# First version of a two-layer GNN forward pass: windowed one-hot scatter in PSUM, indirect gathers, runtime-selected fast and slow edge passes, hand-placed semaphores

A Trainium2 kernel in raw Bass, reviewed for correctness before it was run.

## The reference

~~~python
import numpy as np
import jax
import jax.numpy as jnp
def _softmax(x, axis=-1):
    return jax.nn.softmax(x, axis=axis)
def _gelu(x):
    return jax.nn.gelu(x, approximate=True)
def _silu(x):
    return jax.nn.silu(x)
def _sigmoid(x):
    return jax.nn.sigmoid(x)
def _layernorm(x, axis=-1, eps=1e-05):
    m = jnp.mean(x, axis=axis, keepdims=True)
    v = jnp.var(x, axis=axis, keepdims=True)
    return (x - m) / jnp.sqrt(v + eps)
def _scatter_add(tgt, idx, src, axis=0):
    return tgt.at[idx].add(src)
def _segment_sum(src, seg, n):
    return jax.ops.segment_sum(src, seg, n)
kernel_name = 'mk_gnn_preln_d2_gnn_r8_8cc54d'
def setup_inputs(seed: int=0):
    np.random.seed(seed)
    _w = jnp.asarray
    def _rec_inputs():
        import jax
        import jax.numpy as jnp
        _gk = jax.random.key(seed)
        x = -0.000202 + 1 * jax.random.normal(jax.random.fold_in(_gk, 1), (12500, 64), jnp.float32)
        _s = jax.random.randint(jax.random.fold_in(_gk, 2), (100000,), 0, 12500, jnp.int32)
        _d = jax.random.randint(jax.random.fold_in(_gk, 3), (100000,), 0, 12500, jnp.int32)
        _loop = jnp.arange(12500, dtype=jnp.int32)
        src = jnp.concatenate([_s, _d, _loop])
        dst = jnp.concatenate([_d, _s, _loop])
        _o = jnp.argsort(dst, stable=True)
        src = src[_o]
        dst = dst[_o]
        edge_attr_64 = -8.16379e-05 + 0.999858 * jax.random.normal(jax.random.fold_in(_gk, 12), (212500, 64), jnp.float32)
        return (x, src, dst, edge_attr_64)
    x, src, dst, edge_attr_64 = _rec_inputs()
    def _L0_gnn_setup():
        import jax, jax.numpy as jnp
        import numpy as np
        N_NODES = 12500
        N_EDGES = 200000
        EMB = 64
        BN_EPS = 1e-05
        key = jax.random.key(seed)
        ks = jax.random.split(key, 8)
        node_feats = jax.random.normal(ks[0], (N_NODES, EMB), dtype=jnp.float32)
        edge_feats = jax.random.normal(ks[1], (N_EDGES, EMB), dtype=jnp.float32)
        src = jax.random.randint(ks[2], (N_EDGES,), 0, N_NODES, dtype=jnp.int32)
        dst = jax.random.randint(ks[3], (N_EDGES,), 0, N_NODES, dtype=jnp.int32)
        lim1 = 1.0 / np.sqrt(EMB)
        lim2 = 1.0 / np.sqrt(2 * EMB)
        W1 = jax.random.uniform(ks[4], (EMB, 2 * EMB), minval=-lim1, maxval=lim1, dtype=jnp.float32)
        b1 = jax.random.uniform(ks[5], (2 * EMB,), minval=-lim1, maxval=lim1, dtype=jnp.float32)
        W2 = jax.random.uniform(ks[6], (2 * EMB, EMB), minval=-lim2, maxval=lim2, dtype=jnp.float32)
        b2 = jax.random.uniform(ks[7], (EMB,), minval=-lim2, maxval=lim2, dtype=jnp.float32)
        bn_gamma = jnp.ones((EMB,), dtype=jnp.float32)
        bn_beta = jnp.zeros((EMB,), dtype=jnp.float32)
        return {'node_feats': node_feats, 'edge_feats': edge_feats, 'src': src, 'dst': dst, 'W1': W1, 'b1': b1, 'W2': W2, 'b2': b2, 'bn_gamma': bn_gamma, 'bn_beta': bn_beta}
    _L0_gnn_all = _L0_gnn_setup()
    _L0_gnn_in = {k: v for k, v in _L0_gnn_all.items() if k in ('W1', 'b1', 'W2', 'b2', 'bn_gamma', 'bn_beta')}
    del _L0_gnn_all
    def _L1_gnn_setup():
        import jax, jax.numpy as jnp
        import numpy as np
        N = 12500
        E = 200000
        IN_C = 64
        HID_C = 64
        OUT_C = 64
        GW = 0.8
        EPS = 1e-05
        def _gcn_conv(x, W, b, src, dst, enorm, n):
            xw = x @ W
            msg = xw[src] * enorm[:, None]
            out = jax.ops.segment_sum(msg, dst, num_segments=n)
            return out + b
        key = jax.random.key(seed)
        ks = jax.random.split(key, 8)
        node_features = jax.random.normal(ks[0], (N, IN_C), dtype=jnp.float32)
        edges = jax.random.randint(ks[1], (2, E), 0, N, dtype=jnp.int64)
        s1 = 1.0 / np.sqrt(IN_C)
        s2 = 1.0 / np.sqrt(HID_C)
        W1 = jax.random.uniform(ks[2], (IN_C, HID_C), jnp.float32, -s1, s1)
        b1 = jnp.zeros((HID_C,), jnp.float32)
        W2 = jax.random.uniform(ks[3], (HID_C, OUT_C), jnp.float32, -s2, s2)
        b2 = jnp.zeros((OUT_C,), jnp.float32)
        ln_w = jnp.ones((1,), jnp.float32)
        ln_b = jnp.zeros((1,), jnp.float32)
        return {'node_features': node_features, 'edges': edges, 'W1': W1, 'b1': b1, 'W2': W2, 'b2': b2, 'ln_w': ln_w, 'ln_b': ln_b}
    _L1_gnn_all = _L1_gnn_setup()
    _L1_gnn_in = {k: v for k, v in _L1_gnn_all.items() if k in ('W1', 'b1', 'W2', 'b2', 'ln_w', 'ln_b')}
    del _L1_gnn_all
    return {'x': x, 'src': src, 'dst': dst, 'edge_attr_64': edge_attr_64, 'L0_gnn_W1': _L0_gnn_in['W1'], 'L0_gnn_b1': _L0_gnn_in['b1'], 'L0_gnn_W2': _L0_gnn_in['W2'], 'L0_gnn_b2': _L0_gnn_in['b2'], 'L0_gnn_bn_gamma': _L0_gnn_in['bn_gamma'], 'L0_gnn_bn_beta': _L0_gnn_in['bn_beta'], 'L1_gnn_W1': _L1_gnn_in['W1'], 'L1_gnn_b1': _L1_gnn_in['b1'], 'L1_gnn_W2': _L1_gnn_in['W2'], 'L1_gnn_b2': _L1_gnn_in['b2'], 'L1_gnn_ln_w': _L1_gnn_in['ln_w'], 'L1_gnn_ln_b': _L1_gnn_in['ln_b']}
def reference(x, src, dst, edge_attr_64, L0_gnn_W1, L0_gnn_b1, L0_gnn_W2, L0_gnn_b2, L0_gnn_bn_gamma, L0_gnn_bn_beta, L1_gnn_W1, L1_gnn_b1, L1_gnn_W2, L1_gnn_b2, L1_gnn_ln_w, L1_gnn_ln_b):
    import jax
    import jax.numpy as jnp
    def _L0_gnn_ref(node_feats, edge_feats, src, dst, W1, b1, W2, b2, bn_gamma, bn_beta):
        import jax, jax.numpy as jnp
        import numpy as np
        N_NODES = 12500
        N_EDGES = 200000
        EMB = 64
        BN_EPS = 1e-05
        n_nodes = node_feats.shape[0]
        msg = node_feats[src] + edge_feats
        agg = jax.ops.segment_sum(msg, dst, num_segments=n_nodes)
        h = jax.nn.relu(agg @ W1 + b1) @ W2 + b2
        mean = jnp.mean(h, axis=0)
        var = jnp.mean(jnp.square(h - mean), axis=0)
        h = (h - mean) * jax.lax.rsqrt(var + BN_EPS) * bn_gamma + bn_beta
        return h
    def _L1_gnn_ref(node_features, edges, W1, b1, W2, b2, ln_w, ln_b):
        import jax, jax.numpy as jnp
        import numpy as np
        N = 12500
        E = 200000
        IN_C = 64
        HID_C = 64
        OUT_C = 64
        GW = 0.8
        EPS = 1e-05
        def _gcn_conv(x, W, b, src, dst, enorm, n):
            xw = x @ W
            msg = xw[src] * enorm[:, None]
            out = jax.ops.segment_sum(msg, dst, num_segments=n)
            return out + b
        n = node_features.shape[0]
        loops = jnp.arange(n, dtype=edges.dtype)
        src = jnp.concatenate([edges[0], loops])
        dst = jnp.concatenate([edges[1], loops])
        deg = jax.ops.segment_sum(jnp.ones_like(dst, dtype=node_features.dtype), dst, num_segments=n)
        dis = jnp.where(deg > 0, jax.lax.rsqrt(deg), 0.0)
        enorm = dis[src] * dis[dst]
        h = jax.nn.relu(_gcn_conv(node_features, W1, b1, src, dst, enorm, n))
        x = GW * h + (1.0 - GW) * h
        x = jax.nn.relu(_gcn_conv(x, W2, b2, src, dst, enorm, n))
        mean = jnp.mean(x)
        var = jnp.mean((x - mean) ** 2)
        x = (x - mean) * jax.lax.rsqrt(var + EPS) * ln_w + ln_b
        return x
    edge_index = jnp.stack([src, dst])
    h = jnp.maximum(_layernorm(x, axis=-1), 0.0)
    x = x + _L0_gnn_ref(h, edge_attr_64, src, dst, L0_gnn_W1, L0_gnn_b1, L0_gnn_W2, L0_gnn_b2, L0_gnn_bn_gamma, L0_gnn_bn_beta)
    h = jnp.maximum(_layernorm(x, axis=-1), 0.0)
    x = x + _L1_gnn_ref(h, edge_index, L1_gnn_W1, L1_gnn_b1, L1_gnn_W2, L1_gnn_b2, L1_gnn_ln_w, L1_gnn_ln_b)
    return x
_drawn_inputs = setup_inputs
def setup_inputs(seed=0):
    import zlib
    import numpy as np
    out = dict(_drawn_inputs(seed))
    spreads = {'L0_gnn_bn_gamma': (1.0, 0.2),
     'L0_gnn_bn_beta': (0.0, 0.1),
     'L1_gnn_b1': (0.0, 0.1),
     'L1_gnn_b2': (0.0, 0.1)}
    factors = {'L0_gnn_b1': 6.486, 'L0_gnn_b2': 8.0}
    for name, (base, spread) in spreads.items():
        noise = np.random.default_rng([zlib.crc32(name.encode()), seed]).standard_normal(out[name].shape)
        drawn = base * np.exp(spread * noise) if base else spread * noise
        out[name] = jnp.asarray(drawn.astype(out[name].dtype))
    for name, factor in factors.items():
        out[name] = (out[name] * factor).astype(out[name].dtype)
    return out
~~~

## The kernel

A first version; none has passed the check yet.

The kernel computes a pre-LayerNorm GIN-style layer followed by a two-convolution GCN layer. It keeps node data in SBUF as 125 partitions by 100 nodes and the aggregate transposed in `acc`. Sorted edges are taken 1280 at a time: source rows are gathered from a DRAM table, a one-hot matrix over a 128-node window is built on VectorE, and TensorE reduces the group into PSUM before it is added to `acc` at a runtime offset. A flag computed from `dst` selects a general slow pass if any group is wider than the window. All ordering is by explicit semaphores, with six gather slots, three one-hot buffers and three PSUM accumulators.

~~~python
from contextlib import ExitStack
import concourse.bass as bass
from concourse import mybir
ALU = mybir.AluOpType
ACT = mybir.ActivationFunctionType
F32 = mybir.dt.float32
I32 = mybir.dt.int32
X = mybir.AxisListType.X
ds = bass.ds
P = 128
F = 64
HID = 128
PN = 125
W = 128
NT = 10
NSLOT = 6
NS = 3
NPS = 3
EPS = 1e-05
GW = 0.8
class Sem:
    def __init__(self, handle):
        self.h = handle
        self.n = 0
    def inc(self, ins, by=1):
        ins.then_inc(self.h, by)
        self.n += by
        return (self.h, self.n)
def kernel_body(nc, x, src, dst, edge, W01, b01, W02, b02, gamma, beta,
                          W11, b11, W12, b12, ln_w, ln_b, out):
    N = x.shape[0]
    E = src.shape[0]
    J = N // PN
    G = E // (P * NT)
    R = E - G * P * NT
    assert N == J * PN and 1 < R <= P
    NG = G + 1
    JF = J * F
    pe, act, dve, pool, sp = nc.tensor, nc.scalar, nc.vector, nc.gpsimd, nc.sync
    def wait(eng, *points):
        for h, n in points:
            eng.wait_ge(h, n)
    with ExitStack() as ctx:
        def sb(name, shape, dt=F32):
            return ctx.enter_context(nc.sbuf_tensor(name, shape, dt))
        def sem(name):
            return Sem(ctx.enter_context(nc.semaphore(name)))
        def dram(name, shape):
            return nc.dram_tensor(name, shape, F32, kind="Internal").ap()
        tables = [dram(f"table{k}", [N, F]) for k in range(3)]
        deg_dram = dram("deg_dram", [1, N])
        acc = sb("acc", [P, N + W])
        big = sb("big", [P, max(N, NSLOT * 2 * NT * F + NS * NT * W)])
        X1 = sb("X1", [P, JF])
        H = sb("H", [P, JF])
        C = sb("C", [P, JF])
        srcT = sb("srcT", [P, NT, G], I32)
        relT = sb("relT", [P, NT, G])
        src_l = sb("src_l", [P, 1], I32)
        dst_l = sb("dst_l", [P, 1], I32)
        dstb_l = sb("dstb_l", [P, 1], I32)
        rel_l = sb("rel_l", [P, 3])
        base = sb("base", [1, NG], I32)
        iota_i = sb("iota_i", [P, W], I32)
        iota = sb("iota", [P, W])
        rowid = sb("rowid", [P, 1], I32)
        rowf = sb("rowf", [P, 1])
        ident = sb("ident", [P, P])
        ones = sb("ones", [P, P])
        w01 = sb("w01", [F, HID])
        w02 = sb("w02", [HID, F])
        w11 = sb("w11", [F, F])
        w12 = sb("w12", [F, F])
        w12a = sb("w12a", [F, F])
        w12b = sb("w12b", [F, F])
        b01c = sb("b01c", [HID, 1])
        rows = sb("rows", [P, 5, F])
        lnwb = sb("lnwb", [P, 2])
        mean = sb("mean", [P, J])
        var = sb("var", [P, J])
        dis = sb("dis", [P, J])
        st = sb("st", [P, 4, F])
        sc = sb("sc", [P, 8])
        epst = sb("epst", [P, 1])
        mm = sb("mm", [P, 16])
        flag = sb("flag", [1, 1], I32)
        g_src = sb("g_src", [P, NT], I32)
        g_dst = sb("g_dst", [P, NT], I32)
        g_cur = sb("g_cur", [P, NT])
        ps_g = [ctx.enter_context(nc.psum_tensor(f"ps_g{i}", [P, 512], F32)) for i in range(NPS)]
        ps_t = [ctx.enter_context(nc.psum_tensor(f"ps_t{i}", [P, 512], F32)) for i in range(2)]
        ps_h = [ctx.enter_context(nc.psum_tensor(f"ps_h{i}", [P, 512], F32)) for i in range(2)]
        ps_s = ctx.enter_context(nc.psum_tensor("ps_s", [P, 512], F32))
        def gbuf(k):
            return big[:, k * NT * F:(k + 1) * NT * F].rearrange("p (t f) -> p t f", f=F)
        def ebuf(k):
            return gbuf(NSLOT + k)
        def sbuf(k):
            o = NSLOT * 2 * NT * F + k * NT * W
            return big[:, o:o + NT * W].rearrange("p (t w) -> p t w", w=W)
        s_c = sem("s_c")
        s_in = [sem(f"s_in{i}") for i in range(6)]
        s_v = sem("s_v")
        s_a = sem("s_a")
        s_p = sem("s_p")
        s_k = sem("s_k")
        s_tab = sem("s_tab")
        s_deg = sem("s_deg")
        s_out = sem("s_out")
        s_gat = [sem(f"s_gat{i}") for i in range(NSLOT)]
        s_edg = [sem(f"s_edg{i}") for i in range(NSLOT)]
        s_S = sem("s_S")
        s_mm = sem("s_mm")
        s_add = sem("s_add")
        s_pass = sem("s_pass")
        t_src = sem("t_src")
        t_dst = sem("t_dst")
        t_edg = sem("t_edg")
        t_gat = sem("t_gat")
        t_gd = sem("t_gd")
        t_cur = sem("t_cur")
        t_S = sem("t_S")
        t_mm = sem("t_mm")
        t_add = sem("t_add")
        t_end = sem("t_end")
        def V(ins):
            p = s_v.inc(ins)
            wait(dve, p)
            return p
        edge_g = edge[0:G * P * NT, :].rearrange("(g p t) f -> g p t f", p=P, t=NT)
        edge_r = edge[G * P * NT:E, :]
        src_g = src[0:G * P * NT].rearrange("(g p t) -> g p t", p=P, t=NT)
        dst_g = dst[0:G * P * NT].rearrange("(g p t) -> g p t", p=P, t=NT)
        src_r = src[G * P * NT:E].rearrange("(p a) -> p a", a=1)
        dst_r = dst[G * P * NT:E].rearrange("(p a) -> p a", a=1)
        blocks = [(b, min(P, G - b)) for b in range(0, G, P)]
        NB = len(blocks)
        EG = P * NT
        def raw(k, b, r):
            return acc[0:r, (k * NB + b) * EG:(k * NB + b + 1) * EG]
        xv = x.rearrange("(p j) f -> p (j f)", p=PN)
        for k, a in ((0, dst), (1, src)):
            for b, (g0, r) in enumerate(blocks):
                rows_d = a[g0 * EG:(g0 + r) * EG].rearrange("(g e) -> g e", e=EG)
                p_raw = s_in[k].inc(sp.dma_start(raw(k, b, r).bitcast(I32), rows_d), 16)
            if k == 0:
                p_dst = p_raw
            else:
                p_src = p_raw
        NCH = 4
        JC = J // NCH if J % NCH == 0 else J
        NCH = J // JC
        p_x = []
        for c in range(NCH):
            s = s_in[2] if c == 0 else sem(f"s_x{c}")
            p_x.append(s.inc(act.dma_start(X1[0:PN, c * JC * F:(c + 1) * JC * F],
                                           xv[:, c * JC * F:(c + 1) * JC * F]), 16))
        s_in[3].inc(sp.dma_start(base[0:1, 0:G], dst[0:G * EG].rearrange("(g e) -> e g", e=EG)[0:1, :],
                                allow_slow_non_contiguous=True), 16)
        s_in[3].inc(sp.dma_start(base[0:1, G:NG], dst[G * EG:G * EG + 1].rearrange("(a b) -> a b", a=1)), 16)
        s_in[3].inc(sp.dma_start(src_l[0:R, :], src_r), 16)
        s_in[3].inc(sp.dma_start(dst_l[0:R, :], dst_r), 16)
        p_small = s_in[3].inc(sp.dma_start(
            dstb_l[0:R, :], dst[G * EG:G * EG + 1].rearrange("(a b) -> a b", a=1).broadcast_to([R, 1])), 16)
        for t, a in ((w01, W01), (w02, W02), (w11, W11), (w12, W12)):
            s_in[4].inc(sp.dma_start(t[:, :], a), 16)
        s_in[4].inc(sp.dma_start(b01c[:, :], b01.rearrange("(a b) -> a b", b=1)), 16)
        for i, a in enumerate((b02, gamma, beta, b11, b12)):
            s_in[4].inc(sp.dma_start(rows[:, i, :], a.rearrange("(a b) -> a b", a=1).broadcast_to([P, F])), 16)
        for i, a in enumerate((ln_w, ln_b)):
            p_w = s_in[4].inc(sp.dma_start(lnwb[:, i:i + 1], a.rearrange("(a b) -> a b", a=1).broadcast_to([P, 1])), 16)
        p_i0 = s_k.inc(pool.iota(iota_i[:, :], pattern=[[1, W]], base=0, channel_multiplier=0))
        p_i1 = s_k.inc(pool.iota(rowid[:, :], pattern=[[0, 1]], base=0, channel_multiplier=1))
        wait(dve, p_i1)
        V(dve.tensor_copy(iota[:, :], iota_i[:, :]))
        V(dve.tensor_copy(rowf[:, :], rowid[:, :]))
        p_id = V(dve.tensor_scalar(ident[:, :], iota[:, 0:P], rowf[:, 0:1], None, ALU.is_equal))
        V(dve.memset(epst[:, :], EPS))
        V(dve.memset(mm[:, :], 0.0))
        p_ones = V(dve.memset(ones[:, :], 1.0))
        relf = [big[0:r, b * EG:(b + 1) * EG] for b, (g0, r) in enumerate(blocks)]
        srcf = [big[0:r, (NB + b) * EG:(NB + b + 1) * EG] for b, (g0, r) in enumerate(blocks)]
        wait(dve, p_dst)
        for b, (g0, r) in enumerate(blocks):
            V(dve.tensor_copy(relf[b], raw(0, b, r).bitcast(I32)))
            V(dve.tensor_copy(mm[0:r, 15:16], relf[b][:, 0:1]))
            V(dve.tensor_scalar(relf[b], relf[b], mm[0:r, 15:16], None, ALU.subtract))
            V(dve.tensor_reduce(mm[0:r, 4 * b:4 * b + 1], relf[b], X, ALU.max))
            V(dve.tensor_reduce(mm[0:r, 4 * b + 1:4 * b + 2], relf[b], X, ALU.min))
        wait(dve, p_src)
        for b, (g0, r) in enumerate(blocks):
            p_raw2 = V(dve.tensor_copy(srcf[b], raw(1, b, r).bitcast(I32)))
        wait(dve, p_small)
        V(dve.tensor_copy(rel_l[0:R, 0:1], dst_l[0:R, :]))
        V(dve.tensor_copy(rel_l[0:R, 1:2], dstb_l[0:R, :]))
        V(dve.tensor_tensor(rel_l[0:R, 2:3], rel_l[0:R, 0:1], rel_l[0:R, 1:2], ALU.subtract))
        V(dve.tensor_copy(mm[0:R, 12:13], rel_l[0:R, 2:3]))
        V(dve.tensor_copy(mm[0:R, 13:14], rel_l[0:R, 2:3]))
        V(dve.tensor_reduce(mm[:, 14:15], mm[:, 0:14], X, ALU.max))
        V(dve.tensor_reduce(mm[:, 15:16], mm[:, 0:14], X, ALU.min))
        V(dve.tensor_scalar(mm[:, 0:1], mm[:, 14:15], float(W - 1), None, ALU.is_gt))
        V(dve.tensor_scalar(mm[:, 1:2], mm[:, 15:16], 0.0, None, ALU.is_lt))
        p_f = V(dve.tensor_tensor(mm[:, 2:3], mm[:, 0:1], mm[:, 1:2], ALU.add))
        tq = []
        k = 0
        free = {}
        nt_b = 512 // G if G < 512 else 1
        nt_b = min(nt_b, NT)
        for what, mats in (("src", srcf), ("rel", relf)):
            for t0 in range(0, NT, nt_b):
                n = min(nt_b, NT - t0)
                pt = ps_t[k % 2]
                wait(pe, p_raw2, p_id, *([free[k - 2]] if k >= 2 else []))
                for i in range(n):
                    for b, (g0, r) in enumerate(blocks):
                        last = pe.transpose(pt[:, i * G + g0:i * G + g0 + r],
                                            mats[b][:, t0 + i:EG:NT], ident[0:r, 0:r])
                p_t = s_p.inc(last)
                wait(dve, p_t)
                tgt = srcT if what == "src" else relT
                free[k] = V(dve.tensor_copy(tgt[:, t0:t0 + n, :],
                                            pt[:, 0:n * G].rearrange("p (t g) -> p t g", g=G)))
                k += 1
            if what == "src":
                p_srcT = free[k - 1]
        p_relT = free[k - 1]
        wait(pe, p_f, p_ones)
        p_fs = s_p.inc(pe.matmul(ps_s[0:1, 0:1], mm[:, 2:3], ones[:, 0:1], start=True, stop=True))
        wait(dve, p_fs)
        V(dve.tensor_scalar(mm[0:1, 3:4], ps_s[0:1, 0:1], 0.0, None, ALU.is_gt))
        p_flag = V(dve.tensor_copy(flag[:, :], mm[0:1, 3:4]))
        wait(dve, p_t)
        p_zero = V(dve.memset(acc[:, :], 0.0))
        engines = [pe, dve, pool, sp]
        for eng in engines:
            wait(eng, p_flag)
        fv = nc.values_load(flag[0:1, 0:1], engines=[e.engine for e in engines], min_val=0, max_val=1)
        def bc_f(t, j0, j1):
            return t[0:PN, j0:j1].rearrange("p (j a) -> p j a", a=1).broadcast_to([PN, j1 - j0, F])
        def v3(t, j0, j1):
            return t[0:PN, j0 * F:j1 * F].rearrange("p (j f) -> p j f", f=F)
        def norm_table(k, ready, scale):
            done = []
            for c in range(NCH):
                j0, j1 = c * JC, (c + 1) * JC
                wait(dve, ready[c])
                V(dve.tensor_reduce(mean[0:PN, j0:j1], v3(X1, j0, j1), X, ALU.add))
                V(dve.tensor_scalar(mean[0:PN, j0:j1], mean[0:PN, j0:j1], 1.0 / F, None, ALU.mult))
                p = V(dve.tensor_tensor(v3(H, j0, j1), v3(X1, j0, j1), bc_f(mean, j0, j1), ALU.subtract))
                wait(act, p)
                p = s_a.inc(act.activation(C[0:PN, j0 * F:j1 * F], H[0:PN, j0 * F:j1 * F], ACT.Square))
                wait(dve, p)
                p = V(dve.tensor_reduce(var[0:PN, j0:j1], v3(C, j0, j1), X, ALU.add))
                wait(act, p)
                p = s_a.inc(act.activation(var[0:PN, j0:j1], var[0:PN, j0:j1], ACT.Sqrt,
                                           bias=epst[0:PN, 0:1], scale=1.0 / F))
                wait(dve, p)
                V(dve.reciprocal(var[0:PN, j0:j1], var[0:PN, j0:j1]))
                if scale is not None:
                    V(dve.tensor_tensor(var[0:PN, j0:j1], var[0:PN, j0:j1], scale[0:PN, j0:j1], ALU.mult))
                p = V(dve.scalar_tensor_tensor(out=v3(H, j0, j1), in0=v3(H, j0, j1), scalar=0.0,
                                               in1=bc_f(var, j0, j1), op0=ALU.max, op1=ALU.mult))
                wait(sp, p)
                done.append(p)
                s_tab.inc(sp.dma_start(tables[k].rearrange("(p j) f -> p (j f)", p=PN)[:, j0 * F:j1 * F],
                                       H[0:PN, j0 * F:j1 * F]), 16)
            return done
        turn = [0]
        fast_engines = [pe, dve, pool, sp]
        point = {}
        def edge_matmuls(ps, t, parts, S, gb, eb, first, stop):
            if eb is not None:
                pe.matmul(ps[0:F, 0:W], eb[0:parts, t, :], S[0:parts, t, :], start=first, stop=False)
                pe.matmul(ps[F:F + 1, 0:W], ones[0:parts, 0:1], S[0:parts, t, :], start=first, stop=stop)
            return pe.matmul(ps[0:F, 0:W], gb[0:parts, t, :], S[0:parts, t, :],
                             start=first and eb is None, stop=stop)
        def fast_pass(k, acc_ready):
            rows_a = F + 1 if k == 0 else F
            tab = (s_tab.h, s_tab.n)
            wait(pool, p_srcT, p_small, tab)
            wait(pe, p_ones)
            wait(dve, acc_ready)
            pend = None
            def add(pend):
                g, n = pend
                wait(dve, point["mm", n])
                if n > 0:
                    wait(dve, point["add", n - 1])
                b = dve.value_load(base[0:1, g:g + 1], min_val=0, max_val=N - 1)
                win = acc[0:rows_a, ds(b, W)]
                point["add", n] = s_add.inc(dve.tensor_tensor(win, win, ps_g[n % NPS][0:rows_a, 0:W], ALU.add))
            for g in range(NG):
                n = turn[0]
                turn[0] += 1
                slot = n % NSLOT
                parts, nt = (P, NT) if g < G else (R, 1)
                if n >= NSLOT:
                    wait(pool, point["mm", n - NSLOT])
                    if k == 0:
                        wait(sp, point["mm", n - NSLOT])
                for t in range(nt):
                    idx = srcT[:, t, g:g + 1] if g < G else src_l[0:R, 0:1]
                    point["gat", n] = s_gat[slot].inc(pool.indirect_dma_start(
                        out=gbuf(slot)[0:parts, t, :], out_offset=None, in_=tables[k],
                        in_offset=bass.IndirectOffsetOnAxis(ap=idx, axis=0)), 16)
                if k == 0:
                    if g == 0:
                        wait(sp, p_t)
                    if g < G:
                        d = sp.dma_start(ebuf(slot), edge_g[g])
                    else:
                        d = sp.dma_start(ebuf(slot)[0:R, 0, :], edge_r)
                    point["edg", n] = s_edg[slot].inc(d, 16)
                if n >= NS:
                    wait(dve, point["mm", n - NS])
                if g < G:
                    rel = relT[:, :, g:g + 1].broadcast_to([P, NT, W])
                    it = iota[:, :].rearrange("p (a w) -> p a w", a=1).broadcast_to([P, NT, W])
                    ins = dve.tensor_tensor(sbuf(n % NS), rel, it, ALU.is_equal)
                else:
                    ins = dve.tensor_scalar(sbuf(n % NS)[0:R, 0, :], iota[0:R, :], rel_l[0:R, 2:3], None, ALU.is_equal)
                point["S", n] = s_S.inc(ins)
                wait(pe, point["S", n], point["gat", n])
                if k == 0:
                    wait(pe, point["edg", n])
                if n >= NPS:
                    wait(pe, point["add", n - NPS])
                for t in range(nt):
                    last = edge_matmuls(ps_g[n % NPS], t, parts, sbuf(n % NS), gbuf(slot),
                                        ebuf(slot) if k == 0 else None, t == 0, t == nt - 1)
                point["mm", n] = s_mm.inc(last)
                if pend is not None:
                    add(pend)
                pend = (g, n)
            add(pend)
            wait(dve, point["add", pend[1]])
        def take(eng, s, n=1):
            eng.wait_ge(s.h, n)
            eng.sem_clear(s.h)
        def slow_group(k, g, parts, nt):
            rows_a = F + 1 if k == 0 else F
            if parts == P:
                a, b = src_g[ds(g, 1)], dst_g[ds(g, 1)]
                a, b = (v.rearrange("a p t -> (a p) t") for v in (a, b))
                e = edge_g[ds(g, 1)].rearrange("a p t f -> (a p) t f")
            else:
                a, b = src_r, dst_r
                e = edge_r.rearrange("p (t f) -> p t f", t=1)
            sp.dma_start(g_src[0:parts, 0:nt], a).then_inc(t_src.h, 16)
            sp.dma_start(g_dst[0:parts, 0:nt], b).then_inc(t_dst.h, 16)
            if k == 0:
                sp.dma_start(ebuf(0)[0:parts, 0:nt, :], e).then_inc(t_edg.h, 16)
            take(pool, t_src, 16)
            for t in range(nt):
                pool.indirect_dma_start(
                    out=gbuf(0)[0:parts, t, :], out_offset=None, in_=tables[k],
                    in_offset=bass.IndirectOffsetOnAxis(ap=g_src[0:parts, t:t + 1], axis=0)).then_inc(t_gat.h, 16)
            pool.wait_ge(t_gat.h, 16 * nt)
            pool.dma_reset(range(t_gat.h.num, t_gat.h.num + 1))
            pool.sem_clear(t_gat.h)
            pool.sem_inc(t_gd.h, 1)
            take(dve, t_dst, 16)
            dve.tensor_copy(g_cur[0:parts, 0:nt], g_dst[0:parts, 0:nt]).then_inc(t_cur.h, 1)
            take(dve, t_cur)
            take(pe, t_gd)
            if k == 0:
                take(pe, t_edg, 16)
            with nc.Fori(0, (N + W - 1) // W, 1, engines=[pe.engine, dve.engine]) as w:
                cur = g_cur[0:parts, 0:nt].rearrange("p (t a) -> p t a", a=1).broadcast_to([parts, nt, W])
                it = iota[0:parts, :].rearrange("p (a w) -> p a w", a=1).broadcast_to([parts, nt, W])
                dve.tensor_tensor(sbuf(0)[0:parts, 0:nt, :], cur, it, ALU.is_equal).then_inc(t_S.h, 1)
                take(pe, t_S)
                for t in range(nt):
                    last = edge_matmuls(ps_g[0], t, parts, sbuf(0), gbuf(0),
                                        ebuf(0) if k == 0 else None, t == 0, t == nt - 1)
                last.then_inc(t_mm.h, 1)
                take(dve, t_mm)
                dve.tensor_scalar(g_cur[0:parts, 0:nt], g_cur[0:parts, 0:nt], float(W), None,
                                  ALU.subtract).then_inc(t_cur.h, 1)
                win = acc[0:rows_a, ds(w * W, W)]
                dve.tensor_tensor(win, win, ps_g[0][0:rows_a, 0:W], ALU.add).then_inc(t_add.h, 1)
                take(dve, t_add)
                take(dve, t_cur)
            dve.sem_inc(t_end.h, 1)
            take(sp, t_end)
        def slow_pass(k, acc_ready):
            wait(pool, (s_tab.h, s_tab.n))
            wait(sp, p_t)
            wait(pe, p_ones)
            wait(dve, acc_ready)
            with nc.Fori(0, G, 1, engines=[e.engine for e in engines]) as g:
                slow_group(k, g, P, NT)
            slow_group(k, None, R, 1)
        def run_pass(k, acc_ready):
            with nc.If(fv):
                slow_pass(k, acc_ready)
            with nc.Else():
                fast_pass(k, acc_ready)
            p = s_pass.inc(dve.memset(sc[0:1, 7:8], 0.0))
            wait(dve, p)
            return p
        norm_table(0, p_x, None)
        p_acc = run_pass(0, p_zero)
        wait(sp, p_acc)
        p_d = s_deg.inc(sp.dma_start(deg_dram, acc[F:F + 1, 0:N]), 16)
        wait(sp, p_d)
        p_deg = s_deg.inc(sp.dma_start(dis[0:PN, :], deg_dram.rearrange("a (p j) -> (a p) j", p=PN)), 16)
        wait(dve, p_deg)
        p = V(dve.tensor_scalar(dis[0:PN, :], dis[0:PN, :], 1.0, None, ALU.add))
        wait(act, p)
        p = s_a.inc(act.activation(dis[0:PN, :], dis[0:PN, :], ACT.Sqrt))
        wait(dve, p)
        V(dve.reciprocal(dis[0:PN, :], dis[0:PN, :]))
        hidT = big
        CW = 500 if N % 500 == 0 else 250
        p_mh = {}
        p_hid = {}
        wait(pe, p_w, p_acc)
        wait(act, p_w)
        for c in range(N // CW):
            if c >= 2:
                wait(pe, p_hid[c - 2])
            p_mh[c] = s_p.inc(pe.matmul(ps_h[c % 2][:, 0:CW], w01[:, :], acc[0:F, c * CW:(c + 1) * CW],
                                        start=True, stop=True))
            wait(act, p_mh[c])
            p_hid[c] = s_a.inc(act.activation(hidT[:, c * CW:(c + 1) * CW], ps_h[c % 2][:, 0:CW], ACT.Relu,
                                              bias=b01c[:, 0:1]))
        wait(pe, p_hid[c])
        def by_node(featT, K, wt, use):
            freed = {}
            for c, j0 in enumerate(range(0, J, 8)):
                j1 = min(J, j0 + 8)
                ps = ps_t[c % 2]
                if c >= 2:
                    wait(pe, freed[c - 2])
                for j in range(j0, j1):
                    last = pe.matmul(ps[0:PN, (j - j0) * F:(j - j0 + 1) * F],
                                     featT[0:K, j:j + (PN - 1) * J + 1:J], wt[:, :], start=True, stop=True)
                p = s_p.inc(last)
                wait(dve, p)
                freed[c] = use(j0, j1, ps[0:PN, 0:(j1 - j0) * F].rearrange("p (j f) -> p j f", f=F))
            return p
        def bc_row(t, n):
            return t.rearrange("p (a f) -> p a f", a=1).broadcast_to([PN, n, F])
        wait(dve, p_w)
        by_node(hidT, HID, w02, lambda j0, j1, ps: V(dve.tensor_tensor(
            v3(C, j0, j1), ps, bc_row(rows[0:PN, 0, :], j1 - j0), ALU.add)))
        def node_sum(dst_ap, col):
            n = col.shape[1]
            wait(pe, (s_v.h, s_v.n))
            p = s_p.inc(pe.matmul(ps_s[0:PN, 0:n], ones[0:PN, 0:PN], col, start=True, stop=True))
            wait(dve, p)
            return p
        cf = C[0:PN, :].rearrange("p (j f) -> p f j", f=F)
        V(dve.tensor_reduce(st[0:PN, 0, :], cf, X, ALU.add))
        node_sum(None, st[0:PN, 0, :])
        V(dve.tensor_scalar(st[0:PN, 0, :], ps_s[0:PN, 0:F], 1.0 / N, None, ALU.mult))
        p = V(dve.tensor_tensor(v3(C, 0, J), v3(C, 0, J), bc_row(st[0:PN, 0, :], J), ALU.subtract))
        wait(act, p)
        p = s_a.inc(act.activation(H[0:PN, :], C[0:PN, :], ACT.Square))
        wait(dve, p)
        V(dve.tensor_reduce(st[0:PN, 1, :], H[0:PN, :].rearrange("p (j f) -> p f j", f=F), X, ALU.add))
        node_sum(None, st[0:PN, 1, :])
        p = V(dve.tensor_scalar(st[0:PN, 2, :], ps_s[0:PN, 0:F], 1.0 / N, None, ALU.mult))
        wait(act, p)
        p = s_a.inc(act.activation(st[0:PN, 2, :], st[0:PN, 2, :], ACT.Sqrt, bias=epst[0:PN, 0:1]))
        wait(dve, p)
        V(dve.reciprocal(st[0:PN, 2, :], st[0:PN, 2, :]))
        V(dve.tensor_tensor(st[0:PN, 2, :], st[0:PN, 2, :], rows[0:PN, 1, :], ALU.mult))
        p_x1 = []
        for c in range(NCH):
            j0, j1 = c * JC, (c + 1) * JC
            V(dve.tensor_tensor(v3(C, j0, j1), v3(C, j0, j1), bc_row(st[0:PN, 2, :], JC), ALU.mult))
            V(dve.tensor_tensor(v3(C, j0, j1), v3(C, j0, j1), bc_row(rows[0:PN, 2, :], JC), ALU.add))
            p_x1.append(V(dve.tensor_tensor(v3(X1, j0, j1), v3(X1, j0, j1), v3(C, j0, j1), ALU.add)))
        def self_loops(ready):
            freed = {}
            accv = acc[0:F, 0:N].rearrange("f (p j) -> f j p", j=J)
            for c, j0 in enumerate(range(0, J, 4)):
                j1 = min(J, j0 + 4)
                wait(pe, ready)
                if c >= 2:
                    wait(pe, freed[c - 2])
                for j in range(j0, j1):
                    last = pe.transpose(ps_h[c % 2][0:F, (j - j0) * PN:(j - j0 + 1) * PN],
                                        H[0:PN, j * F:(j + 1) * F], ident[0:PN, 0:PN])
                p = s_p.inc(last)
                wait(act, p)
                freed[c] = s_a.inc(act.copy(accv[:, j0:j1, :], ps_h[c % 2][0:F, 0:(j1 - j0) * PN]
                                            .rearrange("f (j p) -> f j p", p=PN)))
            return freed[c]
        V(dve.tensor_scalar(w12a[:, :], w12[:, :], GW, None, ALU.mult))
        p_w12 = V(dve.scalar_tensor_tensor(out=w12b[:, :], in0=w12[:, :], scalar=1.0 - GW, in1=w12a[:, :],
                                           op0=ALU.mult, op1=ALU.add))
        wait(pe, p_w12)
        done = norm_table(1, p_x1, dis)
        p_acc = run_pass(1, self_loops(done[-1]))
        wait(pe, p_acc)
        def conv(bias, last_op):
            def use(j0, j1, ps):
                V(dve.tensor_tensor(v3(C, j0, j1), ps, bc_f(dis, j0, j1), ALU.mult))
                V(dve.tensor_tensor(v3(C, j0, j1), v3(C, j0, j1), bc_row(rows[0:PN, bias, :], j1 - j0), ALU.add))
                return last_op(j0, j1)
            return use
        by_node(acc, F, w11, conv(3, lambda j0, j1: V(dve.scalar_tensor_tensor(
            out=v3(H, j0, j1), in0=v3(C, j0, j1), scalar=0.0, in1=bc_f(dis, j0, j1),
            op0=ALU.max, op1=ALU.mult))))
        p_h = (s_v.h, s_v.n)
        wait(sp, p_h)
        s_tab.inc(sp.dma_start(tables[2].rearrange("(p j) f -> p (j f)", p=PN), H[0:PN, :]), 16)
        p_acc = run_pass(2, self_loops(p_h))
        wait(pe, p_acc)
        by_node(acc, F, w12b, conv(4, lambda j0, j1: V(dve.tensor_scalar(
            C[0:PN, j0 * F:j1 * F], C[0:PN, j0 * F:j1 * F], 0.0, None, ALU.max))))
        V(dve.tensor_reduce(sc[0:PN, 0:1], C[0:PN, :], X, ALU.add))
        node_sum(None, sc[0:PN, 0:1])
        V(dve.tensor_scalar(sc[0:PN, 1:2], ps_s[0:PN, 0:1], 1.0 / (N * F), None, ALU.mult))
        p = V(dve.tensor_scalar(C[0:PN, :], C[0:PN, :], sc[0:PN, 1:2], None, ALU.subtract))
        wait(act, p)
        p = s_a.inc(act.activation(H[0:PN, :], C[0:PN, :], ACT.Square, accum_out=sc[0:PN, 2:3]))
        wait(pe, p)
        node_sum(None, sc[0:PN, 2:3])
        p = V(dve.tensor_scalar(sc[0:PN, 3:4], ps_s[0:PN, 0:1], 1.0 / (N * F), None, ALU.mult))
        wait(act, p)
        p = s_a.inc(act.activation(sc[0:PN, 3:4], sc[0:PN, 3:4], ACT.Sqrt, bias=epst[0:PN, 0:1]))
        wait(dve, p)
        V(dve.reciprocal(sc[0:PN, 3:4], sc[0:PN, 3:4]))
        V(dve.tensor_tensor(sc[0:PN, 3:4], sc[0:PN, 3:4], lnwb[0:PN, 0:1], ALU.mult))
        outv = out.rearrange("(p j) f -> p (j f)", p=PN)
        for c in range(NCH):
            a, b = c * JC * F, (c + 1) * JC * F
            V(dve.tensor_scalar(C[0:PN, a:b], C[0:PN, a:b], sc[0:PN, 3:4], lnwb[0:PN, 1:2], ALU.mult, ALU.add))
            p = V(dve.tensor_tensor(X1[0:PN, a:b], X1[0:PN, a:b], C[0:PN, a:b], ALU.add))
            wait(sp, p)
            s_out.inc(sp.dma_start(outv[:, a:b], X1[0:PN, a:b]), 16)
        sp.wait_ge(s_out.h, s_out.n)
        sp.wait_ge(s_tab.h, s_tab.n)
        sp.wait_ge(s_deg.h, s_deg.n)
_INS = ['x', 'src', 'dst', 'edge_attr_64', 'L0_gnn_W1', 'L0_gnn_b1', 'L0_gnn_W2', 'L0_gnn_b2',
        'L0_gnn_bn_gamma', 'L0_gnn_bn_beta', 'L1_gnn_W1', 'L1_gnn_b1', 'L1_gnn_W2', 'L1_gnn_b2',
        'L1_gnn_ln_w', 'L1_gnn_ln_b']
def kernel(**inputs):
    import numpy as _np
    import concourse.bacc as _bacc
    from concourse import mybir as _mybir
    from concourse.bass_utils import run_bass_kernel_spmd as _run
    nc = _bacc.Bacc("TRN2", target_bir_lowering=False, num_devices=1)
    arrays, args = {}, []
    for name in _INS:
        a = _np.ascontiguousarray(inputs[name])
        arrays[f"in_{name}_dram"] = a
        args.append(nc.dram_tensor(f"in_{name}_dram", a.shape, _mybir.dt.from_np(a.dtype), kind="ExternalInput").ap())
    out = nc.dram_tensor("out_0_dram", inputs['x'].shape, _mybir.dt.float32, kind="ExternalOutput").ap()
    kernel_body(nc, *args, out)
    r = _run(nc, [arrays], core_ids=[0])
    return r.results[0]["out_0_dram"]
~~~

## The check

The check is the build for the chip, then a run in the instruction-level simulator with its race detector on. The run must end, and the outputs must be finite and agree with the reference within bounds. The ways it can end:

A. it passes
B. a data race: two accesses to the same memory (SBUF, PSUM or DRAM) that nothing orders, a PSUM bank conflict among them
C. a semaphore race: a wait that different increments can meet, or an increment or clear that is not ordered with a wait and can change what the wait sees
D. deadlock or hang: instructions wait on each other for ever, whether the build finds the cycle, the simulator stops, or the run times out
E. NaN or inf turns up in an output or on the way
F. wrong values: finite, but they differ from the reference by more than the check allows
G. a read of memory that was never written or still holds another tile's data, or an access out of bounds
H. the build refuses the kernel: no space, an operand or instruction that the hardware rules do not allow, or a check of the builder such as low-precision accumulation
I. the chip stops the program with an error

## The review, before the run

Sizes: N=12500, J=100, G=166, R=20, NG=167, NCH=4, JC=25. SBUF takes about 199,000 bytes per partition: `acc` 50,512, `big` 50,000, X1/H/C 76,800, `srcT`+`relT` 13,280, the rest about 8,300. The Trainium skill's SBUF page gives about 208 KiB usable, so it fits. PSUM is 3+2+2+1 = 8 banks, exactly full.

**Branch.** A 1280-edge group at mean degree 17 spans about 75 nodes, so 128 is far off and `fv` is 0. Only `fast_pass` runs. `slow_pass` must still build, but it never calls `Sem.inc`, so Python's counts match the taken path.

**`big`, the most reused buffer.**
- It first holds `relf`/`srcf` (columns 0–5119). Gathers then overwrite it, and `wait(pool, p_srcT, ...)` alone would not cover the `rel` transposes. `wait(eng, p_flag)` does: `p_flag` follows every `wait(dve, p_t)` of the transpose loop. SP has the same wait.
- It then becomes `hidT`. ACT waits for `p_mh[c]`, and PE issued that after `p_acc`, so all gathers, edge loads and S reads are finished.
- In pass 1 the pool's `point["mm", n - NSLOT]` refers to pass 0 and does not protect `hidT`. The `tab` wait (128) does: those DMAs follow DVE work that waited for `by_node`.

**Rings.** S is rewritten after `mm n-3`, `ps_g` after `add n-3`, gather and edge slots after `mm n-6`. DVE emits S(n) before add(n-1), and PE's mm(n) needs only add(n-3), so there is no cycle. Overlapping windows are serialized by `wait(dve, point["add", n - 1])`.

**Semaphores.** Every shared DMA semaphore is awaited only at the total issued so far: `s_in[3]` 80, `s_in[4]` 192, `s_tab` 64/128/144. The next DMA on `s_tab` or a slot is issued only after the dependent pass or matmul. `s_gat` peaks near 13,400.

**PSUM groups.** With k=0, `ps[0:F]` and `ps[F:F + 1]` are both opened with `start=first` in one bank. The Trainium skill's PSUM page makes a zero region bank × written quadrants; these are quadrants 0–1 and quadrant 2, so the second start does not wipe the first sum. In `by_node`, eight `start=True` matmuls share a bank, but none accumulates and clearing bits leaves data. `ps_t`, `ps_h` and `ps_s` reuse is covered by `freed`, `p_hid`, `p_acc` or the latest `s_v`.

**H and `acc`.** Table DMAs read H; its next writer runs after the pass, ordered through pool, PE and DVE. Self-loop copies write `acc[0:F]` after PE's earlier reads; the degree DMA reads only row 64. DVE then waits for `acc_ready`.

**Indices.** `srcT[p,t,g]` is edge g·1280+10p+t, the same order as `edge_g`. Three transposed columns take 3·166=498 of 512. The largest window end is 12499+128=12627, below 12628. `by_node` stops at 99+12400+1=12500. Node p·100+j agrees in x, `dis`, transposes and output.

**Uninitialised reads.** `mm` and `acc` are memset, `relT`/`srcT` are fully written, and the tail group touches only 20 rows of one t. `accum_out` is taken to write a fresh sum.

**Numerics.** All data is fp32. Degree gets +1 for the extra loop, `acc` starts from H for self loops, and `dis` is applied on both sides. 0.8·W12+0.2·W12 folds the mix correctly. Row indices follow `(b02, gamma, beta, b11, b12)`. Variances are two-pass.

**Least trust.** The builder's view of the control-flow area deserves the least trust: `nc.If`/`nc.Fori` on engine subsets, per-engine `sem_clear`, 501 `value_load` offsets, and the one-column matmul output at partition 64. The last is a legal column-tile start by the skill's TensorE page. Nothing else there contradicts a rule that can be checked.

Chances: A 0.62, B 0.08, C 0.04, D 0.05, E 0.02, F 0.06, G 0.02, H 0.10, I 0.01.

Forecast: A

## The result

The version passed the check.

## Why

The pass agrees with the code. It shows no run with a part removed, so every slip named below is not run.

**`big` at the first pass.** The scratch `relf`/`srcf` occupies columns 0–5119, under gather slots and edge slots 0–1. SP waits on `p_t` at `g == 0`, and every engine in `engines` waits on `p_flag`, which DVE raises after the transpose loop's last `wait(dve, p_t)`. Pool is covered again by `tab`, because the table stores follow DVE work issued after that wait. Waiting on `p_srcT` only would have let gathers land on `relf` during its transposes.

**`big` between passes 0 and 1.** `hidT` takes the same bytes. For the first six groups of pass 1, `point["mm", n - NSLOT]` names matmuls of pass 0, which say nothing about `hidT`. The printed wait that protects it is `wait(pool, p_srcT, p_small, tab)` with `s_tab` at 128. Those stores follow DVE instructions that had waited for every `by_node` matmul. A `tab` left at 64 would allow a gather into `hidT`, and a gather from an unwritten `tables[1]`.

**Rings.** Six gather slots, three one-hot buffers and three PSUM accumulators are each guarded by the consumer of that slot's previous use: `mm n-6`, `mm n-3`, `add n-3`. DVE emits S(n) before add(n-1). PE's mm(n) waits for S(n) and add(n-3), both earlier in DVE's order than anything that needs mm(n), so no cycle forms between PE and DVE. The slot waits of the gathers and edge loads for n reach back only to mm n-6.

**Overlapping windows in `acc`.** Groups advance by about 75 nodes with a 128-column window, so neighbouring adds share columns. `wait(dve, point["add", n - 1])` orders them. The Trainium skill's VectorE page says program order alone does not make a same-engine read after write safe. Without that line no semaphore orders one add before the next. The same page also measured that one intervening VectorE op removed the staleness, and here a one-hot build stands between all but the last two adds, so stale sums on a chip are not shown for most of them.

**Two sums in one bank.** Edge features and gathered rows share `ps[0:F, 0:W]`; the degree row is `ps[F:F + 1, 0:W]`. The second `start=first` clears partitions 64–95 only, by the skill's PSUM page (bank × written quadrants). A degree row in a quadrant shared with features would have cleared their bits, and by the same page its own write would then have set the bits of its columns again across that quadrant. The page says that two groups open in one bank and quadrant cannot both use the start flag.

**Counts.** Shared DMA semaphores are awaited at the total issued: `s_in[3]` at 80, `s_in[4]` at 192, `s_tab` at 64, 128 and 144. Waiting on a smaller value could be met by another transfer's increments.

**Numbers.** The largest window end, 12627, stays below 12628. The edges already contain one self loop and the reference's second layer adds another. That gives the `+1.0` on the degree and the `self_loops` seed of `acc`.

**Not settled.** The result does not print the branch taken. In-degree is near 17 with variance near 16, so a 1280-edge span varies by about two nodes around 75. The fast pass is therefore almost certainly what ran. The build accepted `slow_pass`, but its values and semaphores are then unproved. The margin to the bounds is not shown either.

## On a chip

The quadrant-wise clearing that keeps the feature and degree sums apart is measured on trn2 according to the skill's PSUM page, so that part has support beyond the simulator. Nothing shown settles timing, the accuracy of the ScalarE `Sqrt` table on silicon (the skill's ScalarE page gives it a loose budget), or the slow pass on a chip.

## The review in hindsight

The forecast was right. The deciding step was to follow `big` through its three lives and see that in pass 1 the ring wait "refers to pass 0 and does not protect `hidT`", then to find the `tab` wait that does. The quadrant argument for the two open sums and the S(n)-before-add(n-1) order closed the next two risks.

One step was imprecise. The review says "`wait(pool, p_srcT, ...)` alone would not cover the `rel` transposes". That call also contains `tab`, whose stores follow DVE work issued after `wait(dve, p_t)`, so the call does cover them. `p_srcT` by itself would not. The verdict is unaffected.

The branch claim rested on the mean span of 75 alone. A spread estimate of about two nodes would have made it firm. The review rightly put its least trust in the control-flow calls, where the printed code gives the least to check.

## What to carry to other kernels

When one buffer serves several phases, ask of each ring wait at a phase boundary which phase its count belongs to, then find the separate wait that covers the phase in between. When two accumulations share a PSUM bank, list the 32-partition quadrants each one writes before accepting two start flags. When a runtime flag chooses between paths, estimate which path the inputs take, and do not count a pass as evidence for the values or semaphores of a path that did not run.
